# A change to a kernel

A Trainium2 kernel in raw Bass. Each change is traced through the code before it is run; then its result is given, and at the end why.

## The inputs

The reference program's inputs, by name, type and shape:

~~~text
x: float32 [8, 512, 256]
ctx_1024: float32 [8, 512, 256]
mask_BxS2_ff0: float32 [8, 512]
mask_Bx1xS_if1: int32 [8, 1, 512]
g_xattn: float32 [2]
g_ffn: float32 [2]
L0_xattn_Wq: float32 [256, 256]
L0_xattn_bq: float32 [256]
L0_xattn_Wk: float32 [256, 256]
L0_xattn_bk: float32 [256]
L0_xattn_Wv: float32 [256, 256]
L0_xattn_bv: float32 [256]
L0_xattn_Wp: float32 [256, 256]
L0_xattn_bp: float32 [256]
L0_ffn_gate_weight: float32 [32, 256]
L0_ffn_gate_up_proj: float32 [32, 384, 256]
L0_ffn_down_proj: float32 [32, 256, 192]
L1_xattn_Wq: float32 [256, 256]
L1_xattn_bq: float32 [256]
L1_xattn_Wk: float32 [256, 256]
L1_xattn_bk: float32 [256]
L1_xattn_Wv: float32 [256, 256]
L1_xattn_bv: float32 [256]
L1_xattn_Wo: float32 [256, 256]
L1_xattn_bo: float32 [256]
L1_ffn_wg: float32 [256, 8]
L1_ffn_w1: float32 [8, 256, 1024]
L1_ffn_b1: float32 [8, 1024]
L1_ffn_w2: float32 [8, 1024, 256]
L1_ffn_b2: float32 [8, 256]
~~~

## The kernel

This version passes the check below. Parts that the changes do not touch are left out, as marked.

~~~python
from contextlib import ExitStack
import concourse.bass as bass
from concourse import mybir
from concourse.alu_op_type import AluOpType as ALU
F32 = mybir.dt.float32
BF16 = mybir.dt.bfloat16
U32 = mybir.dt.uint32
I32 = mybir.dt.int32
ACT = mybir.ActivationFunctionType
AX = mybir.AxisListType
P = 128
B, S, D = 8, 512, 256
T = B * S
# ... lines 14 to 35 left out
def sb(c, ctx, name, shape, dt=F32):
    return ctx.enter_context(c.nc.sbuf_tensor(name, shape, dt))
class Semaphores:
# ... lines 39 to 45 left out
    def __exit__(self, *_):
# ... lines 47 to 50 left out
def wait(eng, sem, value):
    if isinstance(value, int) and value <= 0:
        return
    eng.wait_ge(sem, value)
# ... lines 55 to 58 left out
def pipeline(eng, n_items, prologue, iteration):
    prologue((0, 0))
    iteration((0, 0), (0, 1))
    with eng.Fori(1, n_items // 2) as it:
        iteration((it - 1, 1), (it, 0))
        iteration((it, 0), (it, 1))
    iteration((n_items // 2 - 1, 1), None)
def constants(c, g_xattn, g_ffn, table, rows1, x1, x3):
# ... lines 67 to 69 left out
    c.before = sb(c, ctx, "before", [P, P], BF16)
# ... lines 71 to 82 left out
    c.lanes = sb(c, ctx, "lanes", [P, P], BF16)
    c.tok1 = sb(c, ctx, "tok1", [P, 1])
# ... lines 85 to 89 left out
    with ExitStack() as tmp:
        ii = sb(c, tmp, "ii", [P, 1024], I32)
        empty = sb(c, tmp, "empty", [P, SPARE // P, W1])
        sem = lambda n: tmp.enter_context(nc.semaphore(n))
# ... lines 94 to 97 left out
        def _(sp):
# ... lines 99 to 104 left out
        def _(act):
# ... lines 106 to 108 left out
        def _(dve):
# ... lines 110 to 112 left out
            dve.tensor_copy(empty[:, :, D:D + 1], ii[:, 200:200 + SPARE // P].unsqueeze(2)).then_inc(empty_set, 1)
# ... lines 114 to 118 left out
            dve.tensor_copy(c.lanes[:, :], ii[:, 256:256 + P])
            dve.tensor_copy(c.tile_no[:, :], ii[:, 512:512 + NT * (SLOTS // P)])
            dve.tensor_copy(c.tok1[:, :], ii[:, 384:385])
# ... lines 122 to 128 left out
        def _(pool):
# ... lines 130 to 153 left out
                pool.affine_select(out=m[:, :], in_=m[:, :], compare_op=ALU.not_equal, fill=1.0,
                                   base=0, pattern=[[-1, P]], channel_multiplier=1)
            pool.affine_select(out=c.before[:, :], in_=c.before[:, :], compare_op=ALU.is_gt, fill=0.0,
                               base=0, pattern=[[1, P]], channel_multiplier=-1)
            pool.affine_select(out=c.hide_st[:, :], in_=c.hide_st[:, :], compare_op=ALU.is_ge, fill=HIDDEN,
                               base=0, pattern=[[1, P]], channel_multiplier=-1)
            pool.affine_select(out=c.hide_max[:, :], in_=c.hide_max[:, :], compare_op=ALU.is_ge, fill=HIDDEN,
                               base=0, pattern=[[-1, P]], channel_multiplier=1).then_inc(tables, 1)
            pool.wait_ge(tables, 2)
N_BANK = 2
N_MX, N_ST = 2, 3
# ... lines 165 to 171 stand in the diff
    36: ("shift", 1, 0, 0, 0), 39: ("o", 0, 1, 0, 0), 40: ("y", -1, 0, 0, 1), 41: ("y", -1, 1, 0, 0),
    43: ("v", 2, 1, 0, 1), 45: ("lg", -1, 0, 0, 0), 47: ("v", 2, 1, 1, 1), 51: ("q", 3, 0, 0, 1), 52: ("rank", -1, 0, 0, 0),
# ... lines 174 to 184 stand in the diff
    banks = {}
    for h in range(0, HEADS, 2):
        u = NT * h
        banks[u] = ((h, 0, 0), (h, 2, P))
        banks[u + 2] = ((h, 3, 0),)
        banks[u + 3] = ((h, 1, 0), (h + 1, 1, 2 * P))
        banks[u + 5] = ((h + 1, 0, 0), (h + 1, 2, P))
        banks[u + 7] = ((h + 1, 3, 0),)
    return banks
def score_banks(packed):
    banks = {}
# ... lines 196 to 206 left out
def attention(c, layer, x_in, ctx_in, mask, wq, bq, wk, bk, wv, bv, wp, bp, wroute, x_out, rows,
# ... lines 208 to 210 left out
    E = E0 if layer == 0 else E1
# ... lines 212 to 221 left out
    HALF = HEADS // 2
# ... lines 223 to 233 left out
    with ExitStack() as ctx:
        t_ = lambda name, shape, dt=F32: sb(c, ctx, f"{name}_{layer}", shape, dt)
        phase_sems = ctx.enter_context(Semaphores(nc))
        sem = lambda n: phase_sems(f"{n}_{layer}")
# ... lines 238 to 265 left out
        N_ROW = 2 if layer else 1
        rowb = [t_(f"rowb{i}", [P, NT, W]) for i in range(N_ROW)]
        lgs, ex, rep = t_("lgs", [P, NT, E]), t_("ex", [P, NT, E]), t_("rep", [P, NT, E])
        lmx, rec = t_("lmx", [P, NT]), t_("rec", [P, NT])
        v8, k8 = t_("v8", [P, NT, 8]), t_("k8", [P, NT, 8])
        i8 = t_("i8", [P, NT, 8], U32)
        i8f = t_("i8f", [P, NT, 8])
        sel = t_("sel", [P, NSEL, NT, E], BF16)
        selsum = t_("selsum", [P, NT, E])
        pos, okay = t_("pos", [P, NSEL, NT, E]), t_("okay", [P, NSEL, NT, E])
        base = t_("base", [P, NSEL, E])
        idx = [t_(f"idx{i}", [P, NT, 8], U32) for i in range(2)]
        if layer == 0:
            lo_u, hi_u = t_("lo_u", [P, NT, 8], U32), t_("hi_u", [P, NT, 8], U32)
            lo_f, hi_f = t_("lo_f", [P, NT, 8]), t_("hi_f", [P, NT, 8])
            lo1 = [t_(f"lo1_{i}", [P, 8, P], BF16) for i in range(2)]
            hv = [t_(f"hv{i}", [P, 8, N_HI], BF16) for i in range(2)]
            listed, part_ = t_("listed", [P, NT, N_HI]), t_("part_", [P, NT, N_HI])
            found, missing = t_("found", [P, N_HI]), t_("missing", [P, N_HI])
        if layer:
            mask3 = t_("mask3", [P, B * S], BF16)
            maskc = t_("maskc", [P, B * NT])
        bank_ = lambda n: ctx.enter_context(nc.psum_tensor(f"{n}_{layer}", [P, 512], F32))
        work = [bank_(f"work{i}") for i in range(N_BANK)]
        mxb = [bank_(f"mxb{i}") for i in range(N_MX)]
        stb = [bank_(f"stb{i}") for i in range(N_ST)]
        ob = bank_("ob")
        with ExitStack() as tmp:
            w_in, b_in, stack_ones, w_t, w_put, w_ones, bv_rdy, bv_out, w_chain, b_chain, m_out, m_t, m_rdy, zeroed = (
                tmp.enter_context(nc.semaphore(f"{n}_{layer}")) for n in
                ("w_in", "b_in", "stack_ones", "w_t", "w_put", "w_ones", "bv_rdy", "bv_out", "w_chain", "b_chain", "m_out",
                 "m_t", "m_rdy", "zeroed"))
# ... lines 298 to 300 left out
            if layer == 0:
                route_nat = pt[0:E0, 0, 0:D]
                mrow = pt[0:B, 1, 0:S]
                mparts = parts[0:B, 0, 0:3, 0, :]
            else:
                nat = [pt[:, i, 0:NC * D].rearrange("p (c n) -> p c n", c=NC) for i in range(4)]
                mrow_i = kst[1][0:3, :, :].rearrange("p h s -> p (h s)").bitcast(I32)
                mcol_i = xT[0:B * NT, 0, 0:P].bitcast(I32)
                mcol = xT[0:B * NT, 1, 0:P]
# ... lines 310 to 313 left out
            def _(sp):
# ... lines 315 to 330 left out
                ones = m3T[0][0:3, :].unsqueeze(1).to_broadcast([3, HEADS, S])
# ... lines 332 to 341 left out
            def _(pe):
# ... lines 343 to 347 left out
                else:
                    for m, bank in enumerate((work[0], work[1], mxb[0], mxb[1])):
                        for co in range(NC):
                            for ci in range(NC):
                                last = pe.transpose(bank[:, ci * D + co * P:ci * D + (co + 1) * P],
# ... lines 353 to 355 left out
                    pe.transpose(stb[0][:, 0:B * NT], mcol, c.ident[0:B * NT, 0:B * NT]).then_inc(w_t, 1)
# ... lines 357 to 361 left out
            def _(dve):
# ... lines 363 to 374 left out
                dve.tensor_copy(bv3, bv_s[:, :].unsqueeze(2).to_broadcast([P, NC, 3])).then_inc(bv_rdy, 1)
                if layer == 0:
                    dve.tensor_scalar(mrow, mrow, 1.0 / SCALE, None, ALU.mult).then_inc(m_rdy, 1)
# ... lines 378 to 384 left out
                    dve.tensor_scalar(wp_s[:, :, :], wp_s[:, :, :], c.gates[:, 0:1], None, ALU.mult).then_inc(bv_rdy, 1)
                    dve.wait_ge(w_t, 1)
                    dve.tensor_copy(wr_s[:, :, :], work[0][:, 0:NC * E0].rearrange("p (c e) -> p c e", c=NC)).then_inc(w_put, 1)
                else:
                    dve.tensor_scalar(mcol, mcol_i, 0.0, None, ALU.not_equal).then_inc(m_t, 1)
                    dve.tensor_scalar(mask3[0:3, :], mrow_i, 0.0, None, ALU.not_equal).then_inc(m_t, 1)
                    for n, (s_, bank) in enumerate(((wq_s, work[0]), (wk_s, work[1]), (wv_s, mxb[0]))):
                        dve.wait_ge(w_t, n + 1)
                        dve.tensor_copy(s_[:, :, :], bank[:, :].rearrange("p (c n) -> p c n", c=NC))
                    dve.wait_ge(w_t, 4)
                    dve.tensor_scalar(wp_s[:, :, :], mxb[1][:, :].rearrange("p (c n) -> p c n", c=NC),
                                      c.gates[:, 1:2], None, ALU.mult).then_inc(bv_rdy, 1)
                    dve.wait_ge(w_t, 5)
                    dve.tensor_copy(maskc[:, :], stb[0][:, 0:B * NT]).then_inc(w_put, 1)
# ... lines 399 to 403 left out
                def three(dst, src):
# ... lines 405 to 408 left out
                    chain(dve.tensor_scalar(dst[0:3, :], b_h[0], c.ident[0:3, 0:1], None, ALU.mult))
                    for r in (1, 2):
                        chain(dve.scalar_tensor_tensor(out=dst[0:3, :], in0=b_h[r], scalar=c.ident[0:3, r:r + 1],
                                                       in1=dst[0:3, :], op0=ALU.mult, op1=ALU.add))
                if layer:
                    three(bq3, b_f[1])
                chain(dve.tensor_scalar(b_f[0], b_f[0], c.gates[0:3, layer:layer + 1], None, ALU.mult))
# ... lines 416 to 418 left out
        names = ("x_in", "c_in", "res_in", "parts_out", "x_out", "scat0", "scat1", "shift_in0", "shift_in1",
# ... lines 420 to 422 left out
                 "rchain", "lg_rdy", "ex_rdy", "sel_rdy", "idx_rdy", "mrdy", "gate_rdy", "row_out",
                 "hchain", "lo_rdy", "lchain")
        s = {n: sem(n) for n in names}
        full = {kind: sem(f"{kind}_full") for kind in PER_ITEM}
        evac = {kind: sem(f"{kind}_evac") for kind in PER_ITEM}
        stack_in = [[sem(f"stack_in{i}_{g}") for g in range(GROUPS)] for i in range(2)]
        N_STACK = 16 * (13 if causal else 12)
        block = ctx.enter_context(nc.Block())
        ITERATIONS = range(-3, B + 2)
        def item(it, k):
            return it + k if 0 <= it + k < B else None
        def bank_of(kind, t):
            return work[BANK[kind, t]]
# ... lines 436 to 453 left out
        def _(sp):
# ... lines 455 to 457 left out
            def load_ctx(n):
                wait(sp, full["c"], 2 * n)
# ... lines 460 to 471 left out
            def stack(n, g):
# ... lines 473 to 479 left out
                if causal:
                    sp.dma_start(kst[par][ROW_MASK:ROW_MASK + 3, 4 * g:4 * g + 4, :],
                                 mask_dram[:, n:n + 1, :].to_broadcast([3, 4, S])).then_inc(stack_in[par][g], 16)
# ... lines 483 to 497 left out
            for it in ITERATIONS:
                prev, cur, nxt, nn, n3 = (item(it, k) for k in range(-1, 4))
                if nxt is not None:
                    stack(nxt, 3)
                if cur is not None:
                    shift(cur, 1)
                if nn is not None and nn + 1 < B:
                    load_ctx(nn + 1)
                if n3 is not None and n3 + 1 < B:
# ... lines 507 to 510 left out
                if prev is not None:
                    store(prev)
                if nn is not None:
                    stack(nn, 1)
                if prev is not None and cur is not None:
                    load_residual(cur)
                if nxt is not None:
                    shift(nxt, 0)
                if nn is not None:
                    stack(nn, 2)
                if layer == 0 and prev is not None:
                    store_rows(prev)
                if layer == 0 and cur is not None:
                    for dst in c.spares[cur::B]:
                        sp.dma_start(dst, c.blank[0:dst.shape[0], 0:dst.shape[1]]).then_inc(c.empty0, 16)
            sp.wait_ge(s["x_out"], 16 * B)
            if layer == 0:
                sp.wait_ge(s["row_out"], 16 * B)
                sp.wait_ge(c.empty0, 16 * len(c.spares))
        @block.tensor
        def _(pe):
            held = [None] * N_BANK
            def bank_free(kind, b, t):
                bank = BANK[kind, t]
                if held[bank]:
                    before, value = held[bank]
                    pe.wait_ge(evac[before], value)
                held[bank] = (kind, PER_ITEM[kind] * b + t + 1)
            def trip(kind, b, t, part):
                out = bank_of(kind, t)
                if part == 0:
                    bank_free(kind, b, t)
                if kind == "x" or kind == "c":
# ... lines 544 to 549 left out
                    for i in range(NT):
                        done = pe.transpose(out[:, i * P:(i + 1) * P], src[:, i, t * P:(t + 1) * P], c.ident[:, :])
                elif kind == "q":
                    if t == 0 and part == 0:
                        pe.wait_ge(evac["x"], 2 * b + 2)
                    done = pe.matmul(out[:, :], wq_s[:, part, t * P:(t + 1) * P], xT[:, part, :],
                                     start=part == 0, stop=part == 1 and not layer)
                    if layer and part == 1:
                        done = pe.matmul(out[:, :], bq3[:, t * P:(t + 1) * P], mask3[:, b * S:(b + 1) * S], start=False, stop=True)
                elif kind == "k":
                    if t == 0 and part == 0:
                        pe.wait_ge(evac["c"], 2 * b + 2)
                    done = pe.matmul(out[:, :], wk_s[:, part, t * P:(t + 1) * P], cT[:, part, :], start=part == 0, stop=part == 1)
                elif kind == "v":
                    tt = 2 * t + part
                    for ci in range(NC):
                        done = pe.matmul(out[:, part * D:(part + 1) * D], cT[:, ci, tt * P:(tt + 1) * P], wv_s[:, ci, :],
                                         start=ci == 0, stop=ci == NC - 1)
                elif kind == "o":
                    pe.wait_ge(s["ob_evac"], 4 * b + t + 1)
                    for i in range(NT):
                        done = pe.transpose(out[:, i * P:(i + 1) * P], oT[t % 2][:, i * P:(i + 1) * P], c.ident[:, :])
                elif kind == "n":
                    if t == 0:
                        pe.wait_ge(evac["o"], 4 * b + 4)
                    for i in range(NT):
                        done = pe.transpose(out[:, i * P:(i + 1) * P], on[:, i, t * P:(t + 1) * P], c.ident[:, :])
                elif kind == "p":
                    if t == 0 and part == 0:
                        pe.wait_ge(evac["n"], 2 * b + 2)
                    tt = 2 * t + part
                    for ci in range(NC):
                        pe.matmul(out[:, part * D:(part + 1) * D], onT[:, ci, tt * P:(tt + 1) * P], wp_s[:, ci, :],
                                  start=ci == 0, stop=False)
                    done = pe.matmul(out[:, part * D:(part + 1) * D], c.onesb[:, :], bp3[:, :], start=False, stop=True)
                elif kind == "y":
                    if t == 0:
                        pe.wait_ge(s["row_rdy"], b + 1)
                    for i in range(NT):
                        done = pe.transpose(out[:, i * P:(i + 1) * P], rowb[b % N_ROW][:, i, t * P:(t + 1) * P], c.ident[:, :])
                elif kind == "lg":
                    pe.wait_ge(evac["y"], 2 * b + 2)
                    for i in range(NT):
                        for ci in range(NC):
                            done = pe.matmul(out[:, i * E:(i + 1) * E], yT[:, ci, i * P:(i + 1) * P], wr_s[:, ci, :],
                                             start=ci == 0, stop=ci == NC - 1)
                elif kind == "rank":
                    pe.wait_ge(s["sel_rdy"], b + 1)
                    for k in range(NSEL):
                        for i in range(NT + 1):
                            o = (k * (NT + 1) + i) * E
                            if i < NT:
                                done = pe.matmul(out[:, o:o + E], c.before[:, :], sel[:, k, i, :], start=True, stop=i == 0)
                            for ii in range(i):
                                done = pe.matmul(out[:, o:o + E], c.onesb[:, :], sel[:, k, ii, :],
                                                 start=i == NT and ii == 0, stop=ii == i - 1)
                elif kind == "list":
                    pe.wait_ge(s["lo_rdy"], 4 * b + part + 1)
                    for k in range(8):
                        done = pe.matmul(out[:, N_HI * part:N_HI * (part + 1)], lo1[part % 2][:, k, :], hv[part % 2][:, k, :],
                                         start=k == 0, stop=k == 7)
                else:
                    pe.wait_ge(s["mrdy"], 2 * b + t + 1)
                    for qt in range(NT):
                        done = pe.matmul(out[0:3 * HALF, qt * P:(qt + 1) * P],
                                         m3[t][:, qt, :, :].rearrange("p r h -> p (r h)"), c.identb[:, :], start=True, stop=True)
                if part == 1 or kind not in TWO_PARTS:
                    done.then_inc(full[kind], 1)
            def maxima(n, u):
                par = n % 2
                rows_used = STACK + 3 if causal else STACK
                if u % 16 == 0:
                    pe.wait_ge(stack_in[par][u // 16], N_STACK * (n // 2 + 1))
                if u not in MAX_BANKS:
# ... lines 624 to 633 left out
            def scores(b, u):
# ... lines 635 to 641 left out
                bank = stb[no % N_ST]
                for h, kt, at in SCORE_BANKS[u]:
                    to = at if PACKED else q_from(kt)
                    last = pe.matmul(bank[:, to:to + S - q_from(kt)], kst[par][0:ROWS, h, kt * P:(kt + 1) * P],
                                     qst[par][0:ROWS, h, q_from(kt):S], start=True, stop=not causal)
                    if causal:
                        last = pe.matmul(bank[:, to:to + P], c.identb[:, :], c.hide_st[:, :], start=False, stop=True)
                last.then_inc(s["st_full"], 1)
            def values(b, g, call):
                at = sorted(VALUE_CALLS)[call]
                if g == 0 and call == 0:
                    pe.wait_ge(evac["v"], 2 * b + 2)
                scored = sum(u < 16 * (g + 1) and u // 16 == g and {kt for _, kt, _ in SCORE_BANKS[u]} <= USED[at] for u in SCORE_BANKS)
                pe.wait_ge(s["st_free"], N_SCORE * b + N_SCORE // GROUPS * g + scored)
                if call == 0:
                    wait(pe, s["ob_evac"], 4 * b + g)
                for kt in VALUE_CALLS[at]:
                    for j in range(4):
                        last = pe.matmul(ob[32 * j:32 * j + 32, q_from(kt):S], va[b % 3][:, kt, 4 * g + j, :],
                                         weights_of(b, g, kt, j), start=kt == 0, stop=kt == VALUE_CALLS[max(VALUE_CALLS)][-1],
# ... lines 662 to 668 stand in the diff
                    if nxt is not None:
                        maxima(nxt, u)
                    for call, at in enumerate(sorted(VALUE_CALLS)):
                        if u == at - 16 and prev is not None:
                            values(prev, GROUPS - 1, call)
                        if u >= at and (u - at) % 16 == 0 and cur is not None:
# ... lines 675 to 682 stand in the diff
                if u not in SCORE_BANKS:
                    return
                no = N_SCORE * b + SCORE_NO[u]
                if PACKED and u % 16 in (0, 7):
                    wait(act, s["pt_free"], N_CALL * b + u // 16 * 2 - (1 if u % 16 == 0 else 0))
                if not PACKED and u % 4 == 0:
                    last = quad(b, u) - PT_SLOTS // 4
                    wait(act, s["pt_free"], last // (4 // len(VALUE_CALLS)) + 1)
                act.wait_ge(s["st_full"], no + 1)
                q0 = 0 if PACKED else q_from(SCORE_BANKS[u][0][1])
                act.activation(pt[:, slot(b, u), q0:S], stb[no % N_ST][:, q0:S], ACT.Exp, scale=SCALE).then_inc(s["st_free"], 1)
            def outputs(b, g):
                act.wait_ge(s["pt_free"], N_CALL * b + len(VALUE_CALLS) * (g + 1))
                wait(act, full["o"], 4 * b + g - 1)
                act.activation(oT[g % 2][:, :], ob[:, :], ACT.Copy).then_inc(s["ob_evac"], 1)
            def evacuate(kind, b, t):
                src = bank_of(kind, t)
                act.wait_ge(full[kind], 2 * b + t + 1)
                if kind == "x":
                    wait(act, full["q"], 2 * b)
                    act.activation(xT[:, t, :], src[:, :], ACT.Copy).then_inc(evac["x"], 1)
                elif kind == "c":
                    wait(act, full["v"], 2 * b)
                    act.activation(cT[:, t, :], src[:, :], ACT.Copy).then_inc(evac["c"], 1)
                elif kind == "n":
                    wait(act, full["p"], 2 * b)
                    act.activation(onT[:, t, :], src[:, :], ACT.Copy).then_inc(evac["n"], 1)
                elif kind == "y":
                    wait(act, full["lg"], b)
                    act.activation(yT[:, t, :], src[:, :], ACT.Copy).then_inc(evac["y"], 1)
                elif kind == "v":
                    if t == 0 and b > 2:
                        act.wait_ge(s["pt_free"], N_CALL * (b - 2))
                    act.activation(va[b % 3][:, 2 * t:2 * t + 2, :, 0:DH],
                                   src[:, :].rearrange("p (t h d) -> p t h d", t=2, h=HEADS), ACT.Copy).then_inc(evac["v"], 1)
                else:
# ... lines 719 to 721 left out
                    if layer and side == 0:
                        hi = act.activation(parts[:, 0, 0, t, :], src[:, :], ACT.Copy)
                        done = act.activation(qk[:, 0, t, :], src[:, :], ACT.Copy)
                    else:
                        bias = (bq_s, bk_s)[side][:, t:t + 1]
                        hi = act.activation(parts[:, side, 0, t, :], src[:, :], ACT.Identity, bias=bias)
                        done = act.activation(qk[:, side, t, :], src[:, :], ACT.Identity, bias=bias)
                    if t == 1:
                        hi.then_inc(s["hi_" + kind], 1)
                    done.then_inc(evac[kind], 1)
            def norm1_apply(n, i):
                if i == 0:
                    act.wait_ge(s["rstd_rdy"], n + 1)
                    wait(act, full["x"], 2 * n)
                last = act.activation(xn[:, i, :], xin[:, i, :], ACT.Identity, bias=shift1[:, i:i + 1], scale=rstd[:, i:i + 1])
                if i == NT - 1:
                    last.then_inc(s["xn_rdy"], 1)
            def norm2_apply(b, i):
# ... lines 740 to 745 left out
                last = act.activation(rowb[b % N_ROW][:, i, 0:D], xres[:, i, :], ACT.Identity, bias=shift2[:, i:i + 1],
                                      scale=rstdb[:, i:i + 1])
                if i == NT - 1:
                    last.then_inc(s["row_rdy"], 1)
            def middle(n, side):
                act.wait_ge(s[("rest_q", "rest_k")[side]], n + 1)
                wait(act, s["parts_out"], 16 * n)
                for cc in range(NC):
                    last = act.activation(parts[:, side, 1, cc, :], qk[:, side, cc, :], ACT.Copy)
                last.then_inc(s[("mid_q", "mid_k")[side]], 1)
            def shift_out(n, hf):
# ... lines 757 to 776 stand in the diff
                        middle(nn, 1)
                    if u == 6 and cur is not None:
                        shift_out(cur, 1)
                    if u == 37 and nxt is not None:
                        shift_out(nxt, 0)
                    if u in (16, 17, 18, 20) and n3 is not None:
                        norm1_apply(n3, (16, 17, 18, 20).index(u))
                    if u in (33, 34, 35, 36) and prev is not None:
                        norm2_apply(prev, u - 33)
                    if u == 3 and prev is not None:
                        outputs(prev, 3)
                    if u in (19, 35, 51) and cur is not None:
                        outputs(cur, u // 16 - 1)
                    if u == 47 and prev is not None:
                        route(prev)
                    if u in TRIPS:
                        kind, k, t, part, _ = TRIPS[u]
                        ours = kind in ("x", "c", "n", "y") or kind in ("q", "k", "v") and part == 1
                        if ours and item(it, k) is not None:
                            evacuate(kind, item(it, k), t)
        @block.vector
        def _(dve):
# ... lines 799 to 802 left out
            def norm1_mean(n):
# ... lines 804 to 808 left out
                dve.tensor_scalar(minus1[:, :], mv[:, :, 0], -1.0, None, ALU.mult).then_inc(s["stat_rdy"], 1)
            def maxima(n, u):
# ... lines 811 to 813 left out
                (h, qt, _), *others = MAX_BANKS[u]
# ... lines 815 to 821 left out
            def shift_part(n, hf, r):
                heads = slice(HALF * hf, HALF * hf + HALF)
                link, at = s[f"mchain{hf}"], 4 * n + 2 * r
                if r == 0:
                    dve.wait_ge(s["max_free"], N_MAX * n + N_MAX // 2 * (hf + 1))
                    wait(dve, full["shift"], 2 * n + hf - 1)
# ... lines 828 to 836 left out
            def normalise(b, g):
                src = bank_of("o", g)[:, :].rearrange("p (t j c) -> p t j c", t=NT, j=4)
                dve.wait_ge(full["o"], 4 * b + g + 1)
                dve.reciprocal(rec4[:, :, :], src[:, :, :, DH]).then_inc(s["ochain"], 1)
                if g == 0:
                    wait(dve, full["n"], 2 * b)
                dve.wait_ge(s["ochain"], 4 * b + g + 1)
                dve.tensor_tensor(on[:, :, 4 * DH * g:4 * DH * (g + 1)].rearrange("p t (j d) -> p t j d", j=4), src[:, :, :, 0:DH],
                                  rec4[:, :, :].unsqueeze(3).to_broadcast([P, NT, 4, DH]), ALU.mult).then_inc(evac["o"], 1)
            def add_residual(b, t):
                dve.wait_ge(full["p"], 2 * b + t + 1)
# ... lines 848 to 854 left out
            def norm2_mean(b):
# ... lines 856 to 860 left out
                dve.tensor_scalar(minus2[:, :], mvb[:, :, 0], -1.0, None, ALU.mult).then_inc(s["stat2_rdy"], 1)
            bc = lambda ap: ap.unsqueeze(2).to_broadcast([P, NT, E])
            def route(b, link):
# ... lines 864 to 867 left out
                if link == 0:
                    dve.wait_ge(full["lg"], b + 1)
# ... lines 870 to 894 left out
                elif link == 5:
                    if layer == 0:
                        last = dve.tensor_scalar(selsum[:, :, :], rep[:, :, :], 0.0, None, ALU.is_lt)
                    else:
                        for k in range(2):
                            last = dve.tensor_tensor(sel[:, k, :, :], c.eid[:, :].unsqueeze(1).to_broadcast([P, NT, E]),
                                                     bc(i8f[:, :, k]), ALU.is_equal)
# ... lines 902 to 906 left out
                elif link == 7:
                    last = dve.tensor_tensor(ex[:, :, :], ex[:, :, :], selsum[:, :, :], ALU.mult)
                elif link == 8:
                    if layer:
                        dve.tensor_scalar(rowb[b % N_ROW][:, :, D:D + 1], c.tok0[:, :].unsqueeze(2), float(S * b), None, ALU.add)
                    dve.tensor_tensor(rowb[b % N_ROW][:, :, W - E:W], ex[:, :, :], bc(rec[:, :]), ALU.mult).then_inc(s["gate_rdy"], 1)
                    dve.sem_inc(s["rchain"], 1)
                    return
                elif link == 9:
                    dve.wait_ge(full["rank"], b + 1)
                    for k in range(NSEL):
                        last = dve.tensor_tensor(pos[:, k, :, :], got[:, k, 0:NT, :],
                                                 base[:, k, :].unsqueeze(1).to_broadcast([P, NT, E]), ALU.add)
# ... lines 920 to 922 left out
                elif link == 11:
                    for k in range(NSEL):
                        key = (c.key0[:, :] if layer == 0 else c.key1[:, k, :]).unsqueeze(1).to_broadcast([P, NT, E])
                        last = dve.tensor_tensor(pos[:, k, :, :], key, pos[:, k, :, :], ALU.subtract)
                elif link == 12:
                    last = dve.tensor_tensor(pos[:, :, :, :], pos[:, :, :, :], okay[:, :, :, :], ALU.mult)
                elif link == 13:
                    last = dve.tensor_tensor(pos[:, :, :, :], pos[:, :, :, :], sel[:, :, :, :], ALU.mult)
# ... lines 931 to 934 left out
                    else:
                        for k in range(2):
                            last = dve.tensor_reduce(k8[:, :, k], pos[:, k, :, :], AX.X, ALU.max)
                elif link == 15 and layer:
                    wait(dve, s[f"scat{b % 2}"], 16 * NSCAT * (b // 2))
                    dve.tensor_scalar(idx[b % 2][:, :, 0:NK], k8[:, :, 0:NK], -1.0, NOWHERE, ALU.mult, ALU.add).then_inc(s["idx_rdy"], 1)
                    dve.sem_inc(s["rchain"], 1)
                    return
                elif link == 15:
                    last = dve.tensor_scalar(idx[0][:, :, :], k8[:, :, :], -1.0, NOWHERE, ALU.mult, ALU.add)
                elif link == 16:
# ... lines 946 to 951 stand in the diff
                    return
                last.then_inc(s["rchain"], 1)
            def one_hot(b, t, piece):
                if piece == 0:
                    dve.wait_ge(s["idx_rdy"], b + 1)
                    wait(dve, full["list"], 4 * b + t - 1)
                if piece < 2:
                    ks = slice(4 * piece, 4 * piece + 4)
                    dve.tensor_tensor(lo1[t % 2][:, ks, :], c.lanes[:, :].unsqueeze(1).to_broadcast([P, 4, P]),
                                      lo_f[:, t, ks].unsqueeze(2).to_broadcast([P, 4, P]), ALU.is_equal)
# ... lines 962 to 967 stand in the diff
                wait(dve, s["lchain"], b)
                if b:
                    dve.tensor_scalar(part_[:, :, :], got, 0.0, float(S * b), ALU.is_gt, ALU.mult)
                dve.tensor_tensor(listed[:, :, :], got, listed[:, :, :], ALU.add).then_inc(evac["list"], 1)
                dve.wait_ge(evac["list"], b + 1)
                if b:
                    dve.tensor_tensor(listed[:, :, :], listed[:, :, :], part_[:, :, :], ALU.add).then_inc(s["lchain"], 1)
                else:
                    dve.sem_inc(s["lchain"], 1)
            for it in ITERATIONS:
                done, prev, cur, nxt, nn, n3 = (item(it, k) for k in range(-2, 4))
                for u in range(STEPS):
# ... lines 980 to 988 stand in the diff
                    if u == 8 and prev is not None:
                        normalise(prev, 3)
                    if u in (9, 10, 11, 12) and n3 is not None:
                        norm1_stats(n3, u - 9)
                    if u == 13 and n3 is not None:
                        norm1_mean(n3)
                    if u in (17, 22) and prev is not None:
                        add_residual(prev, (17, 22).index(u))
                    if u in (23, 24, 26, 27) and prev is not None:
                        norm2_stats(prev, (23, 24, 26, 27).index(u))
                    if u == 28 and cur is not None:
                        normalise(cur, 0)
                    if u == 29 and prev is not None:
                        norm2_mean(prev)
                    if u in (32, 33, 34) and nxt is not None:
                        shift_part(nxt, 0, u - 32)
                    if u == 39 and cur is not None:
                        normalise(cur, 1)
                    if u in (45, 46) and prev is not None:
                        route(prev, u - 45)
                    if 48 <= u < 54 and prev is not None:
                        route(prev, u - 46)
                    if u == 53 and prev is not None:
                        route(prev, 8)
                    if u == 54 and prev is not None:
                        route(prev, 9)
                        route(prev, 10)
                    if u == 55 and cur is not None:
                        normalise(cur, 2)
                    if 56 <= u < 45 + N_LINK and prev is not None:
                        route(prev, u - 45)
            if token is not None:
                dve.wait_ge(s["lchain"], B)
                dve.scalar_tensor_tensor(out=part_[:, :, :], in0=listed[:, :, :], scalar=0.0, in1=c.tile_no[:, :].rearrange("p (t h) -> p t h", t=NT),
                                         op0=ALU.is_gt, op1=ALU.mult).then_inc(s["lchain"], 1)
                dve.wait_ge(s["lchain"], B + 1)
                dve.tensor_tensor(listed[:, :, :], listed[:, :, :], part_[:, :, :], ALU.add).then_inc(s["lchain"], 1)
                dve.wait_ge(s["lchain"], B + 2)
                dve.tensor_reduce(found[:, :], listed[:, :, :].rearrange("p t h -> p h t"), AX.X, ALU.add).then_inc(s["lchain"], 1)
                dve.wait_ge(s["lchain"], B + 3)
                dve.scalar_tensor_tensor(out=missing[:, :], in0=found[:, :], scalar=0.0, in1=c.spare1[:, :],
                                         op0=ALU.is_equal, op1=ALU.mult).then_inc(s["lchain"], 1)
                dve.wait_ge(s["lchain"], B + 4)
                dve.scalar_tensor_tensor(out=token[:, :], in0=found[:, :], scalar=-1.0, in1=missing[:, :],
                                         op0=ALU.add, op1=ALU.add).then_inc(s["lchain"], 1)
            if tot0 is not None:
                dve.wait_ge(evac["rank"], B)
                dve.tensor_copy(tot0[:, :], base[:, 0, :]).then_inc(s["ochain"], 1)
        @block.gpsimd
        def _(pool):
            def norm1(n):
# ... lines 1040 to 1046 left out
                if layer:
                    pool.tensor_tensor(rstd[:, :], rstd[:, :], maskc[:, n * NT:(n + 1) * NT], ALU.mult).then_inc(s["pchain"], 1)
                    pool.wait_ge(s["pchain"], at + 3)
                pool.tensor_tensor(shift1[:, :], minus1[:, :], rstd[:, :], ALU.mult).then_inc(s["rstd_rdy"], 1)
# ... lines 1051 to 1059 left out
                    last = pool.tensor_tensor(parts[:, side, 2, cc, :], qk[:, side, cc, :], parts[:, side, 1, cc, :], ALU.subtract)
                last.then_inc(s[("lo_q", "lo_k")[side]], 1)
            def norm2(b):
                pool.wait_ge(s["stat2_rdy"], b + 1)
                pool.tensor_scalar(rstdb[:, :], mvb[:, :, 1], EPS, None, ALU.add).then_inc(s["pchain2"], 1)
                pool.wait_ge(s["pchain2"], 2 * b + 1)
                pool.tensor_tensor(rstdb[:, :], rstdb[:, :], c.mhalf[:, :], ALU.pow).then_inc(s["pchain2"], 1)
                pool.wait_ge(s["pchain2"], 2 * b + 2)
                pool.tensor_tensor(shift2[:, :], minus2[:, :], rstdb[:, :], ALU.mult).then_inc(s["rstd2_rdy"], 1)
            def scatter(b, n0, n1):
                pool.wait_ge(s["idx_rdy"], b + 1)
                for n in range(n0, n1):
# ... lines 1072 to 1080 stand in the diff
                    if u == 5 and nn is not None:
                        low(nn, 0)
                    if u == 14 and n3 is not None:
                        norm1(n3)
                    if u == 16 and nn is not None:
                        rest(nn, 1)
                    if u == 22 and nn is not None:
                        low(nn, 1)
                    if u == 29 and prev is not None:
                        norm2(prev)
                    if u == 61 and n3 is not None:
                        rest(n3, 0)
            if layer:
                for par in range(2):
                    pool.wait_ge(s[f"scat{par}"], 16 * NSCAT * (B // 2))
def experts0(c, table, gate_up, down, x, token):
# ... lines 1097 to 1099 left out
    TILES = CAP0 // P
    N_ROW, AHEAD = 6, 4
    with ExitStack() as ctx:
        t_ = lambda name, shape, dt=F32: sb(c, ctx, f"e0_{name}", shape, dt)
# ... lines 1104 to 1120 left out
        bank = [ctx.enter_context(nc.psum_tensor(f"e0_bank{i}", [P, 512], F32)) for i in range(7)]
        x_b, gu_b, dn_b, g_b, u_b, y_b = bank[0], bank[1:3], bank[3], bank[4], bank[5], bank[6]
        block = ctx.enter_context(nc.Block())
        @block.sync
        def _(sp):
# ... lines 1126 to 1132 left out
        def _(pe):
# ... lines 1134 to 1183 left out
        def _(act):
            def evac(e):
                act.wait_ge(s["gu_full"], 2 * e + 1)
                wait(act, s["up_full"], 2 * (e - 1))
                act.activation(guT[e % 2][:, 0, :, :].rearrange("p q f -> p (q f)"), gu_b[0][:, 0:3 * P], ACT.Copy).then_inc(s["gu0_evac"], 1)
                act.wait_ge(s["dn_full"], e + 1)
                wait(act, s["y_full"], e - 2)
                act.activation(dnT[e % 3][:, 0, :], dn_b[:, 0:D], ACT.Copy)
                act.activation(dnT[e % 3][0:FR, 1, :], dn_b[0:FR, D:2 * D], ACT.Copy).then_inc(s["dn_evac"], 1)
# ... lines 1193 to 1200 left out
        def _(dve):
# ... lines 1202 to 1207 left out
            def hidden(e):
# ... lines 1209 to 1211 left out
                dve.tensor_tensor(h[e % 2][:, 0, :], u_b[:, 0:CAP0], sg[:, 0, :], ALU.mult)
                dve.tensor_tensor(h[e % 2][0:FR, 1, :], g_b[0:FR, CAP0:2 * CAP0], sg[0:FR, 1, :], ALU.mult).then_inc(s["h_done"], 1)
            def result(e):
                dve.wait_ge(s["y_full"], e + 1)
                wait(dve, added[(e - 3) % 2], 16 * TILES * ((e - 3) // 2 + 1))
                for i in range(TILES):
                    last = dve.tensor_scalar(y[e % 3][:, i, :], y_b[:, i * D:(i + 1) * D], row[e % N_ROW][:, i, D + e:D + e + 1],
                                             c.gates[:, 2:3], ALU.mult, ALU.mult)
# ... lines 1220 to 1231 left out
        def _(pool):
# ... lines 1233 to 1254 left out
def experts1(c, rows, w1, b1, w2, b2, x, tot0, out):
    nc = c.nc
    TILES, HC = CAP1 // P, F1 // P
    HALF = CAP1 // 2
    with ExitStack() as ctx:
        t_ = lambda name, shape, dt=F32: sb(c, ctx, f"e1_{name}", shape, dt)
# ... lines 1261 to 1283 left out
        def _(sp):
# ... lines 1285 to 1297 left out
            def iteration(cur, nxt):
                if nxt:
                    load(nxt)
# ... lines 1301 to 1305 left out
        def _(pe):
# ... lines 1307 to 1326 left out
            def down(b, blk, nxt=None):
# ... lines 1328 to 1330 left out
                for t in range(2):
                    trip = 2 * blk + t
                    wait(pe, s["y_evac"], at(4, b, trip - 1))
                    for i in range(2):
# ... lines 1335 to 1339 left out
                        if nxt:
                            turn(nxt, 2 * t + i)
# ... lines 1342 to 1345 left out
            def iteration(cur, nxt):
                up(cur, 1, 0, HC)
                down(cur, 0, nxt)
                if nxt:
                    up(nxt, 0, 0, HC)
# ... lines 1351 to 1353 left out
        def _(act):
            def evac(n, k):
                par, cc, hf = n[1], k // 2, k % 2
                act.wait_ge(s["x_full"], at(4, n, k + 1))
                act.activation(xT[par][:, cc, hf * HALF:(hf + 1) * HALF], xb[:, :], ACT.Copy).then_inc(s["x_evac"], 1)
            def hidden(b, blk, ks):
# ... lines 1360 to 1362 left out
                for k in ks:
# ... lines 1364 to 1370 left out
            def iteration(cur, nxt):
                hidden(cur, 1, (0, 2, 4, 6))
                if nxt:
                    for k in range(4):
                        evac(nxt, k)
                    hidden(nxt, 0, (0, 2, 4, 6))
            pipeline(act, E1, prologue, iteration)
        @block.vector
        def _(dve):
            full = tot0[:, :].unsqueeze(2).to_broadcast([P, E1, TILES])
            dve.tensor_tensor(late[:, :, :], c.slot_in[:, :, :], full, ALU.is_ge).then_inc(s["ichain"], 1)
            dve.tensor_scalar(gfl[:, :, :], full, -1.0, float(SLOTS), ALU.mult, ALU.add).then_inc(s["ichain"], 1)
            dve.wait_ge(s["ichain"], 2)
            dve.tensor_tensor(gfl[:, :, :], gfl[:, :, :], late[:, :, :], ALU.mult).then_inc(s["ichain"], 1)
# ... lines 1385 to 1387 left out
            def pick(n, first=False):
# ... lines 1389 to 1392 left out
                dve.tensor_copy(gidx_e[par][:, :].unsqueeze(1), gidx[:, bass.ds(e, 1), :]).then_inc(s["picked"], 1)
                if first:
                    dve.wait_ge(s["bias_in"], 32)
                dve.tensor_copy(b1_e[par][:, :].unsqueeze(1), b1_s[:, bass.ds(e, 1), :]).then_inc(s["small"], 1)
            def gates(n):
# ... lines 1398 to 1402 left out
                dve.tensor_scalar(wcol[par][:, :].unsqueeze(2), row[par][:, :, bass.ds(e + (D + 1), 1)],
                                  c.gates[:, 3:4], None, ALU.mult).then_inc(s["picked"], 1)
            def hidden(b, blk, ks):
# ... lines 1406 to 1408 left out
                for k in ks:
# ... lines 1410 to 1412 left out
            def result(b, blk):
# ... lines 1414 to 1417 left out
                for t in range(2):
                    trip = 2 * blk + t
                    dve.wait_ge(s["y_full"], at(4, b, trip + 1))
                    ys = y[par][:, 2 * trip:2 * trip + 2, :]
                    dve.tensor_tensor(ys, yb[t][:, :].rearrange("p (t d) -> p t d", t=2),
                                      b2_s[:, bass.ds(e, 1), :].to_broadcast([P, 2, D]), ALU.add).then_inc(s["y_evac"], 1)
                    dve.wait_ge(s["y_evac"], at(4, b, trip + 1))
                    for i in (2 * trip, 2 * trip + 1):
                        dve.tensor_scalar(y[par][:, i, :], y[par][:, i, :], wcol[par][:, i:i + 1], None, ALU.mult).then_inc(s["y_done"], 1)
# ... lines 1427 to 1430 left out
            def iteration(cur, nxt):
                if nxt:
                    pick(nxt)
                hidden(cur, 1, (1, 3, 5, 7))
                result(cur, 0)
                if nxt:
                    gates(nxt)
                    hidden(nxt, 0, (1, 3, 5, 7))
# ... lines 1439 to 1441 left out
        def _(pool):
# ... lines 1443 to 1457 left out
            def iteration(cur, nxt):
                if nxt:
                    gather(nxt)
# ... lines 1461 to 1463 left out
def program(nc, a, out):
    with ExitStack() as ctx:
# ... lines 1466 to 1472 left out
        mask_dram = dram("mask_parts", (3, B, S), BF16)
# ... lines 1474 to 1488 left out
def kernel(**inputs):
# ... lines 1490 to 1498 left out
    out = nc.dram_tensor("out_x", (B, S, D), F32, kind="ExternalOutput").ap()
# ... lines 1500 to 1502 left out
~~~

## The check

Each version is built for the chip and then run in the instruction-level simulator with its race detector on. The run must end, and the outputs must be finite and agree with the reference within bounds. A version can fail by a data race, a semaphore race, a deadlock, NaN or inf, wrong values, a read of memory that it has not written, or a refusal by the build. The simulator fills memory that was never written with NaN and refuses most reads of bytes that still belong to an earlier tile.

## Change 1, to the kernel above

~~~diff
--- before.py
+++ after.py
@@ -165,7 +165,6 @@
 TRIPS = {
     0: ("c", 2, 0, 0, 0), 1: ("c", 2, 1, 0, 1),
     3: ("k", 2, 0, 0, 0), 4: ("k", 2, 0, 1, 0), 5: ("shift", 0, 1, 0, 1),
-    18: ("list", -2, 0, 0, 0), 20: ("list", -2, 0, 1, 0), 25: ("list", -2, 0, 2, 0), 28: ("list", -2, 0, 3, 0),
     8: ("o", -1, 3, 0, 1), 9: ("k", 2, 1, 0, 0), 11: ("n", -1, 0, 0, 1), 12: ("k", 2, 1, 1, 0), 13: ("n", -1, 1, 0, 1),
     15: ("p", -1, 0, 0, 0), 16: ("p", -1, 0, 1, 0), 19: ("p", -1, 1, 0, 1), 21: ("p", -1, 1, 1, 1),
     24: ("x", 3, 0, 0, 1), 27: ("o", 0, 0, 0, 1), 31: ("x", 3, 1, 0, 0), 32: ("v", 2, 0, 0, 1), 35: ("v", 2, 0, 1, 1),
@@ -174,11 +173,11 @@
     53: ("q", 3, 0, 1, 1), 55: ("o", 0, 2, 0, 0), 56: ("q", 3, 1, 0, 1), 60: ("q", 3, 1, 1, 1)}
 PER_ITEM = {"x": 2, "q": 2, "c": 2, "k": 2, "v": 2, "o": 4, "n": 2, "p": 2, "y": 2, "lg": 1, "rank": 1, "shift": 2, "list": 1}
 TWO_PARTS = ("q", "k", "v", "p")
-BANK = {(kind, t): bank for kind, _, t, _, bank in TRIPS.values()}
+LIST_AT = {False: (37, 44, 50, 58), True: (18, 20, 25, 28)}
+BANK = {(kind, t): bank for kind, _, t, _, bank in TRIPS.values()} | {("list", 0): 0}
 STEPS = 64
 N_HI = SLOTS // P
-ONE_HOT_AT = (1, 4, 6, 9, 10, 12, 19, 20, 21, 23, 24, 25)
-TOKEN_AT = (7, 13, 22, 26)
+ONE_HOT_AT = (1, 4, 6, 7, 9, 10, 12, 14, 19, 20, 21, 22, 23, 24, 25, 26)
 def whole_banks():
     return {u: ((u // NT, u % NT, 0),) for u in range(STEPS)}
 def shared_banks():
@@ -662,7 +661,7 @@
                                          tile_position=(0, 32 * j))
                 last.then_inc(s["pt_free"], 1)
             for it in ITERATIONS:
-                prev, cur, nxt = (item(it, k) for k in range(-1, 2))
+                done, prev, cur, nxt = (item(it, k) for k in range(-2, 2))
                 for u in range(STEPS):
                     if cur is not None:
                         scores(cur, u)
@@ -675,8 +674,10 @@
                             values(cur, (u - at) // 16, call)
                     if u in TRIPS:
                         kind, k, t, part, _ = TRIPS[u]
-                        if item(it, k) is not None and (kind != "list" or layer == 0):
+                        if item(it, k) is not None:
                             trip(kind, item(it, k), t, part)
+                    if layer == 0 and done is not None and u in LIST_AT[done == B - 1]:
+                        trip("list", done, 0, LIST_AT[done == B - 1].index(u))
         @block.scalar
         def _(act):
             def exps(b, u):
@@ -757,20 +758,14 @@
                 act.wait_ge(full["shift"], 2 * n + hf + 1)
                 wait(act, s[f"shift_in{hf}"], 48 * n)
                 act.activation(m3T[hf][:, :], bank_of("shift", hf)[0:3 * HALF, :], ACT.Copy).then_inc(evac["shift"], 1)
-            def tokens(b, t):
-                act.wait_ge(s["hchain"], 4 * b + t + 1)
-                act.activation(hv[t % 2][:, :, :], hv[t % 2][:, :, :], ACT.Copy, scale=c.tok1[:, 0:1]).then_inc(s["lo_rdy"], 1)
             def route(b):
                 act.wait_ge(s["lg_rdy"], b + 1)
                 act.activation(ex[:, :, :], lgs[:, :, :], ACT.Exp).then_inc(s["ex_rdy"], 1)
             for it in ITERATIONS:
                 prev, cur, nxt, nn, n3 = (item(it, k) for k in range(-1, 4))
-                done = item(it, -2)
                 for u in range(STEPS):
                     if cur is not None:
                         exps(cur, u)
-                    if layer == 0 and done is not None and u in TOKEN_AT:
-                        tokens(done, TOKEN_AT.index(u))
                     if u == 3 and nn is not None:
                         middle(nn, 0)
                     if u == 21 and nn is not None:
@@ -946,6 +941,7 @@
                     dve.tensor_scalar(lo_u[:, :, :], idx[0][:, :, :], P - 1, None, ALU.bitwise_and)
                     last = dve.tensor_scalar(hi_u[:, :, :], idx[0][:, :, :], 7, None, ALU.logical_shift_right)
                 else:
+                    wait(dve, s["lo_rdy"], 4 * b)
                     dve.tensor_copy(lo_f[:, :, :], lo_u[:, :, :])
                     dve.tensor_copy(hi_f[:, :, :], hi_u[:, :, :]).then_inc(s["idx_rdy"], 1)
                     dve.sem_inc(s["rchain"], 1)
@@ -962,6 +958,9 @@
                 elif piece == 2:
                     dve.tensor_tensor(hv[t % 2][:, :, :], c.lanes[:, 0:N_HI].unsqueeze(1).to_broadcast([P, 8, N_HI]),
                                       hi_f[:, t, :].unsqueeze(2).to_broadcast([P, 8, N_HI]), ALU.is_equal).then_inc(s["hchain"], 1)
+                else:
+                    dve.wait_ge(s["hchain"], 4 * b + t + 1)
+                    dve.tensor_scalar(hv[t % 2][:, :, :], hv[t % 2][:, :, :], c.tok1[:, 0:1], None, ALU.mult).then_inc(s["lo_rdy"], 1)
             def enlist(b):
                 got = bank_of("list", 0)[:, 0:NT * N_HI].rearrange("p (t h) -> p t h", t=NT)
                 dve.wait_ge(full["list"], 4 * b + 4)
@@ -980,9 +979,9 @@
                     if nxt is not None and u in MAX_BANKS:
                         maxima(nxt, u)
                     if layer == 0 and done is not None:
-                        if u in ONE_HOT_AT:
-                            one_hot(done, ONE_HOT_AT.index(u) // 3, ONE_HOT_AT.index(u) % 3)
-                        if u == 29:
+                        if u in ONE_HOT_AT and done == B - 1:
+                            one_hot(done, ONE_HOT_AT.index(u) // 4, ONE_HOT_AT.index(u) % 4)
+                        if u == (59 if done < B - 1 else 29):
                             enlist(done)
                     if u < 3 and cur is not None:
                         shift_part(cur, 1, u)
@@ -1072,9 +1071,19 @@
                     i, k = n // NK, n % NK
                     pool.indirect_dma_start(rows, bass.IndirectOffsetOnAxis(idx[b % 2][:, i, k:k + 1], 0), rowb[b % N_ROW][:, i, :], None,
                                             bounds_check=2 * SLOTS - 1, oob_is_err=False).then_inc(s[f"scat{b % 2}"], 16)
+            def one_hot(b, t):
+                pool.wait_ge(s["idx_rdy"], b + 1)
+                wait(pool, full["list"], 4 * b + t - 1)
+                for k in range(8):
+                    pool.tensor_scalar(lo1[t % 2][:, k, :], c.lanes[:, :], lo_f[:, t, k:k + 1], None, ALU.is_equal)
+                for k in range(8):
+                    last = pool.tensor_scalar(hv[t % 2][:, k, :], c.lanes[:, 0:N_HI], hi_f[:, t, k:k + 1], c.tok1[:, 0:1], ALU.is_equal, ALU.mult)
+                last.then_inc(s["lo_rdy"], 1)
             for it in ITERATIONS:
                 done, prev, nn, n3 = item(it, -2), item(it, -1), item(it, 2), item(it, 3)
                 for u in range(STEPS):
+                    if layer == 0 and done is not None and done < B - 1 and u in (24, 31, 38, 45):
+                        one_hot(done, (24, 31, 38, 45).index(u))
                     if layer and done is not None and u in (0, 16, 18, 24):
                         quarter = (0, 16, 18, 24).index(u)
                         scatter(done, NSCAT // 4 * quarter, NSCAT // 4 * (quarter + 1))
~~~

### Trace

**Step 1. Hunks in order.**
- `TRIPS` loses the four "list" entries at u = 18, 20, 25, 28.
- `LIST_AT` is new, `BANK` gets `("list", 0): 0` (PSUM `work[0]`), `ONE_HOT_AT` grows to 16 entries, and `TOKEN_AT` goes.
- The PE loop now computes `done` and issues `trip("list", done, 0, part)` from `LIST_AT`.
- ACT loses `tokens`, which waited on `hchain`, scaled `hv` in place and incremented `lo_rdy`.
- DVE route link 16 gains `wait(dve, s["lo_rdy"], 4 * b)` before rewriting `lo_f` and `hi_f`.
- DVE `one_hot` gains a fourth piece, the scaling of `hv`, which increments `lo_rdy`.
- The DVE loop runs `one_hot` only for done == B - 1, and `enlist` moves to u = 59 for earlier items.
- Pool gains a `one_hot` for done < B - 1 at u = 24, 31, 38, 45. It writes `lo1` and `hv` and increments `lo_rdy`.

**Step 2. Names and signatures.** `BANK` is a dict merged by `|`, so `bank_of("list", 0)` is `work[0]`, as before. `PER_ITEM["list"]` stays, so `full["list"]` and `evac["list"]` still exist. In the PE loop the outer `done` is an item number, while the `done` inside `trip` is local to that function. `LIST_AT[done == B - 1].index(u)` gives part 0 to 3. "list" is not in `TWO_PARTS`, so each part increments `full["list"]` once, 4 per item. These counts hold.

**Step 3. Pool operands.** `pool.tensor_scalar(lo1[t % 2][:, k, :], c.lanes[:, :], lo_f[:, t, k:k + 1], ...)` has SBUF operands only, so the rule that GpSimd cannot touch PSUM is kept. The two pointer scalars of the `hv` form, `hi_f` and `tok1`, are both F32. `tok1` is written by DVE in `constants`, well before attention. Shapes are [P, 128] for `lo1`, and [P, N_HI] for `hv` against `c.lanes[:, 0:N_HI]`. Nothing illegal is seen.

**Step 4. Who orders `lo_f` and `hi_f`?** Pool waits `idx_rdy >= b + 1`, which is put on the `hi_f` copy. The `lo_f` copy precedes it on DVE, and the Trainium skill describes VectorE's queue as strict FIFO. In the other direction, route of item b waits `lo_rdy >= 4b`, which means four increments for every earlier item. For b = 1 that is 4, after Pool's t = 3 of item 0. The write-after-read hazard is closed by that added line.

**Step 5. `lo1` and `hv` reuse.** Pool at t waits `full["list"] >= 4b + t - 1`. For b = 0, t = 2 this is 1, so part 0 has been read by PE before `lo1[0]` is overwritten. For b = 1, t = 0 it is 3, so part 2 of item 0 (also parity 0) is done. For the last item on DVE (b = 7, t = 0) it is 27, which covers part 26, Pool's last use of parity 0. Only the final `hv` instruction carries the increment. Each Q7 core runs its own share in order and the instruction completes only when all eight cores have signalled, so the `lo1` writes are covered too. `hv` is written in one pass on Pool, so it needs no `hchain`. On DVE piece 3 waits `hchain >= 4b + t + 1`, but `hchain` is now incremented only for item 7. Is that reachable?

**Step 6. `hchain` values.** Piece 2 increments `hchain` once per t and runs only for done = B - 1 = 7. Piece 3 waits for 4·7 + 0 + 1 = 29 at t = 0. The printed increments reach 1 at that point, and 4 at most over the whole layer. The only printed `hchain` increment is in piece 2; Pool's `one_hot` never touches it. So in iteration it = 9 DVE would stop at u = 7 for good. That is one hang, at the end of layer 0. An earlier stop is still possible, so the PE order follows.

**Step 7. Is `work[0]` free for the list across u = 37 to 58?** The old list parts sat at 18, 20, 25, 28, and the other entries in that span (19, 21, 24, 27) all use bank 1. The new positions for done < B - 1 are 37, 44, 50, 58. Bank 0 entries of `TRIPS` in that span are 39 `("o", 0, 1, 0, 0)`, 41 `("y", -1, 1, 0, 0)`, 45 `("lg", ...)`, 52 `("rank", ...)` and 55 `("o", 0, 2, 0, 0)`.

**Step 8. First iteration with a list: it = 2, so done = 0, prev = 1, cur = 2, nxt = 3.**
- u = 36: `shift` of item 3, t = 0, takes bank 0; `held[0] = ("shift", 7)`.
- u = 37: `trip("list", 0, 0, 0)` has part 0, so `bank_free` waits `evac["shift"] >= 7`. ACT supplies that in `shift_out(nxt, 0)` at its u = 37. Then `held[0] = ("list", 1)`. Part 0 waits `lo_rdy >= 1`, supplied by Pool at its u = 24. Its matmuls run and `full["list"]` becomes 1.
- u = 39: "o" of item 2, t = 1, part 0, calls `bank_free`. `held[0]` is `("list", 1)`, so PE executes `pe.wait_ge(evac["list"], 1)`.

**Step 9. Who raises `evac["list"]` to 1?** Only `enlist` carries that increment among the printed lines: `dve.tensor_tensor(listed[...], got, listed[...], ALU.add).then_inc(evac["list"], 1)`. `enlist(0)` first executes `dve.wait_ge(full["list"], 4 * b + 4)`, which is 4. `full["list"]` stands at 1, and parts 1, 2, 3 are emitted on the same PE queue at u = 44, 50, 58, behind the wait at u = 39. PE waits are taken in program order, so those parts cannot be issued. DVE cannot get round it either: at u = 39 it runs `normalise(cur, 1)`, which waits `full["o"] >= 4·2 + 1 + 1 = 10`, the increment owed by the blocked trip itself.

**Step 10. Other engines then.** Pool finishes t = 2 (needs `full["list"] >= 1`) and stops at t = 3, which needs 2. ACT reaches `outputs(cur, 2)` at u = 51 at the latest, where it needs `full["o"]` of 9 + 1 = 10. No engine can raise `evac["list"]`. The cycle is PE u = 39 → `enlist` → PE u = 44 to 58, independent of timing.

**Step 11. Weighing.** Operand legality and the Pool/DVE ordering close. Two hangs remain: bank 0 held by an unfinished list across other bank 0 trips in iteration it = 2 (layer 0), and the `hchain` target of 29 in it = 9. The first is certain on every schedule and comes much earlier. No data race was found on the printed path before it. The forecast is that the kernel will stall in layer 0 with PE waiting on `evac["list"]`.

Verdict before the run: it deadlocks (chance of passing: 2 in 100).

### Result

The version deadlocked.

~~~text
DeadlockException: Deadlock detected!
simulate(): machine quiescent with 28 timeline(s) still parked — deadlock:
  core 0 I-2607: parked on SemWait { wait: SyncWait { sync_type: semaphore, id: 193, ant_name: Some("list_evac_0"), wait_mode: sem_ge_imm, wait_value: Some(1), wait_reg: None }, receive_overhead_ns: 12 }
  core 0 I-586: parked on SemWait { wait: SyncWait { sync_type: semaphore, id: 132, ant_name: Some("st_full_0"), wait_mode: sem_ge_imm, wait_value: Some(110), wait_reg: None }, receive_overhead_ns: 0 }
  core 0 I-6253: parked on SemWait { wait: SyncWait { sync_type: semaphore, id: 132, ant_name: Some("st_full_0"), wait_mode: sem_ge_imm, wait_value: Some(106), wait_reg: None }, receive_overhead_ns: 8 }
  core 0 I-7703: parked on SemWait { wait: SyncWait { sync_type: semaphore, id: 173, ant_name: Some("o_full_0"), wait_mode: sem_ge_imm, wait_value: Some(10), wait_reg: None }, receive_overhead_ns: 7 }
[cut]
~~~

## Trying a fix

Steps 8 to 10 found it: `list_evac_0` at 1 is PE's wait at u = 39, and `o_full_0` at 10 is owed behind it. Parts 0 to 3 and `enlist` must fit between bank 0's trips at 16 and 31. Step 6's `hchain` target of 29 needs mending too.

~~~diff
--- before.py
+++ after.py
@@ -174,5 +174,5 @@
 PER_ITEM = {"x": 2, "q": 2, "c": 2, "k": 2, "v": 2, "o": 4, "n": 2, "p": 2, "y": 2, "lg": 1, "rank": 1, "shift": 2, "list": 1}
 TWO_PARTS = ("q", "k", "v", "p")
-LIST_AT = {False: (37, 44, 50, 58), True: (18, 20, 25, 28)}
+LIST_AT = {False: (18, 20, 25, 28), True: (18, 20, 25, 28)}
 BANK = {(kind, t): bank for kind, _, t, _, bank in TRIPS.values()} | {("list", 0): 0}
 STEPS = 64
@@ -960,5 +960,5 @@
                                       hi_f[:, t, :].unsqueeze(2).to_broadcast([P, 8, N_HI]), ALU.is_equal).then_inc(s["hchain"], 1)
                 else:
-                    dve.wait_ge(s["hchain"], 4 * b + t + 1)
+                    dve.wait_ge(s["hchain"], t + 1)
                     dve.tensor_scalar(hv[t % 2][:, :, :], hv[t % 2][:, :, :], c.tok1[:, 0:1], None, ALU.mult).then_inc(s["lo_rdy"], 1)
             def enlist(b):
@@ -982,5 +982,5 @@
                         if u in ONE_HOT_AT and done == B - 1:
                             one_hot(done, ONE_HOT_AT.index(u) // 4, ONE_HOT_AT.index(u) % 4)
-                        if u == (59 if done < B - 1 else 29):
+                        if u == 29:
                             enlist(done)
                     if u < 3 and cur is not None:
@@ -1083,6 +1083,6 @@
                 done, prev, nn, n3 = item(it, -2), item(it, -1), item(it, 2), item(it, 3)
                 for u in range(STEPS):
-                    if layer == 0 and done is not None and done < B - 1 and u in (24, 31, 38, 45):
-                        one_hot(done, (24, 31, 38, 45).index(u))
+                    if layer == 0 and done is not None and done < B - 1 and u in (6, 15, 20, 23):
+                        one_hot(done, (6, 15, 20, 23).index(u))
                     if layer and done is not None and u in (0, 16, 18, 24):
                         quarter = (0, 16, 18, 24).index(u)
~~~

No bank 0 trip now falls between list part 0 and `enlist`. Pool builds t = 2 after PE's part 0 at 18 and t = 3 after part 1 at 20, both before its `norm2`. `norm1` at 14 still precedes the ACT work that PE needs. The last item counts `hchain` from 1 to 4. The remaining risk is a left-out wait that ties Pool's `low` or `rest` to a later step, or a race between Pool and DVE over `lo_rdy`. Chance of passing: 86 in 100.

The patched version passed the check.

The pass confirms the cure: the list leaves `work[0]` before another trip claims it. It does not prove the `hchain` hunk alone, and the patched version was not run on a chip. "Must fit" between 16 and 31 is false: bank 0 has no trip from 56 to 63 either. Given up are the late list slots and Pool's later one-hot steps; Pool keeps the work. `LIST_AT` now has two equal entries.

## Why change 1 failed

The rule comes from the code: a bank stays held until its consumer's count, and an engine's waits pass in program order. Before the change no bank 0 trip stood between the list parts at 18 to 28, `enlist` ran at 29, and the next claim came at 31. The cycle is in the waits themselves, so a chip would hang too (not run).

The trace in hindsight. Steps 8 and 9 decided it, and they hold. Step 10 is false at "where it needs `full["o"]` of 9 + 1 = 10": `outputs(cur, 2)` waits for 4·2 + 2 - 1 = 9, which the trip at u = 27 supplies. ACT likely stops earlier, in `exps`, at one of the printed `st_full_0` waits. Step 1 is false in placing the new `wait(dve, s["lo_rdy"], 4 * b)` in link 16: it stands in the `else` branch after link 16, where `lo_f` and `hi_f` are written; link 16 writes `lo_u` and `hi_u`. Step 4 rests the `lo_f` copy on VectorE's strict FIFO queue, with the increment on the later `hi_f` copy; the patched version keeps that order, and its check reported no race there. Step 6's second fault, 29 against at most 4, is sound but was never reached; the patched version waits for `t + 1`.

To carry over. When a multi-part trip that shares a PSUM bank is moved in a static schedule, list the other trips on that bank between its first and its last part, since any of them waits in order ahead of the remaining parts when the bank is released only after the last part. For a trip between the last part and the consumer, check that the consumer's engine does not wait for that trip before it frees the bank.
